# Pre-norm attention plus FP8-rounded linear block, software-pipelined over 16 batches in raw Bass with hand-placed semaphores

A Trainium2 kernel in raw Bass, reviewed for correctness before it was run.

## The reference

~~~python
import numpy as np
import jax
import jax.numpy as jnp
def _softmax(x, axis=-1):
    return jax.nn.softmax(x, axis=axis)
def _gelu(x):
    return jax.nn.gelu(x, approximate=True)
def _silu(x):
    return jax.nn.silu(x)
def _sigmoid(x):
    return jax.nn.sigmoid(x)
def _layernorm(x, axis=-1, eps=1e-05):
    m = jnp.mean(x, axis=axis, keepdims=True)
    v = jnp.var(x, axis=axis, keepdims=True)
    return (x - m) / jnp.sqrt(v + eps)
def _scatter_add(tgt, idx, src, axis=0):
    return tgt.at[idx].add(src)
def _segment_sum(src, seg, n):
    return jax.ops.segment_sum(src, seg, n)
kernel_name = 'mk_seq_preln_d1_jaxref_r4_85e362'
def setup_inputs(seed: int=0):
    np.random.seed(seed)
    _w = jnp.asarray
    def _L0_attn_setup():
        import jax, jax.numpy as jnp
        import numpy as np
        B, S, D, H = (2, 512, 256, 16)
        HD = D // H
        key = jax.random.key(seed)
        ks = jax.random.split(key, 5)
        return {'x': jax.random.normal(ks[0], (B, S, D), dtype=jnp.float32), 'qkv_w': jax.random.normal(ks[1], (3 * D, D), dtype=jnp.float32) * (1.0 / np.sqrt(D)), 'qkv_b': jax.random.normal(ks[2], (3 * D,), dtype=jnp.float32) * 0.02, 'proj_w': jax.random.normal(ks[3], (D, D), dtype=jnp.float32) * (1.0 / np.sqrt(D)), 'proj_b': jax.random.normal(ks[4], (D,), dtype=jnp.float32) * 0.02}
    _L0_attn_in = _L0_attn_setup()
    def _L0_ffn_setup():
        import jax, jax.numpy as jnp
        import numpy as np
        FP8_MAX = 448.0
        key = jax.random.key(seed)
        k_x, k_w, k_b = jax.random.split(key, 3)
        B, S, IN, OUT = (4, 2048, 256, 256)
        x = jax.random.normal(k_x, (B, S, IN), dtype=jnp.float32)
        w_fp32 = jax.random.normal(k_w, (OUT, IN), dtype=jnp.float32)
        weight_fp8 = w_fp32.astype(jnp.float8_e4m3fn).astype(jnp.float32)
        bias = jax.random.normal(k_b, (OUT,), dtype=jnp.float32)
        input_scale = jnp.ones((1,), dtype=jnp.float32)
        weight_scale = jnp.ones((1,), dtype=jnp.float32)
        return {'x': x, 'weight_fp8': weight_fp8, 'bias': bias, 'input_scale': input_scale, 'weight_scale': weight_scale}
    _L0_ffn_in = _L0_ffn_setup()
    _d = {'L0_attn_x': _L0_attn_in['x'], 'L0_attn_qkv_w': _L0_attn_in['qkv_w'], 'L0_attn_qkv_b': _L0_attn_in['qkv_b'], 'L0_attn_proj_w': _L0_attn_in['proj_w'], 'L0_attn_proj_b': _L0_attn_in['proj_b'], 'L0_ffn_weight_fp8': _L0_ffn_in['weight_fp8'], 'L0_ffn_bias': _L0_ffn_in['bias'], 'L0_ffn_input_scale': _L0_ffn_in['input_scale'], 'L0_ffn_weight_scale': _L0_ffn_in['weight_scale']}
    _x0 = _d['L0_attn_x']
    _d['L0_attn_x'] = jax.random.normal(jax.random.fold_in(jax.random.key(seed), 1), (16, 512, 256), dtype=_x0.dtype)
    del _x0
    return _d
def reference(L0_attn_x, L0_attn_qkv_w, L0_attn_qkv_b, L0_attn_proj_w, L0_attn_proj_b, L0_ffn_weight_fp8, L0_ffn_bias, L0_ffn_input_scale, L0_ffn_weight_scale):
    def _L0_attn_ref(x, qkv_w, qkv_b, proj_w, proj_b):
        import jax, jax.numpy as jnp
        import numpy as np
        B, S, D, H = (2, 512, 256, 16)
        HD = D // H
        b, s, d = x.shape
        qkv = jnp.einsum('bsd,ed->bse', x, qkv_w) + qkv_b
        qkv = qkv.reshape(b, s, 3, H, HD)
        q = jnp.transpose(qkv[:, :, 0], (0, 2, 1, 3))
        k = jnp.transpose(qkv[:, :, 1], (0, 2, 1, 3))
        v = jnp.transpose(qkv[:, :, 2], (0, 2, 1, 3))
        scale = 1.0 / jnp.sqrt(jnp.asarray(HD, dtype=x.dtype))
        scores = jnp.einsum('bhqe,bhke->bhqk', q, k) * scale
        attn = jax.nn.softmax(scores, axis=-1)
        out = jnp.einsum('bhqk,bhke->bhqe', attn, v)
        out = jnp.transpose(out, (0, 2, 1, 3)).reshape(b, s, d)
        out = jnp.einsum('bsd,ed->bse', out, proj_w) + proj_b
        return out
    def _L0_ffn_ref(x, weight_fp8, bias, input_scale, weight_scale):
        import jax, jax.numpy as jnp
        import numpy as np
        FP8_MAX = 448.0
        x_q = jnp.clip(x / input_scale, -FP8_MAX, FP8_MAX)
        x_dq = x_q.astype(jnp.float8_e4m3fn).astype(x.dtype) * input_scale
        w_dq = weight_fp8 * weight_scale
        out = jnp.einsum('bsi,oi->bso', x_dq, w_dq) + bias
        return out
    x = L0_attn_x
    x = x + _L0_attn_ref(_layernorm(x, axis=-1), L0_attn_qkv_w, L0_attn_qkv_b, L0_attn_proj_w, L0_attn_proj_b)
    x = x + _L0_ffn_ref(_layernorm(x, axis=-1), L0_ffn_weight_fp8, L0_ffn_bias, L0_ffn_input_scale, L0_ffn_weight_scale)
    return x
_drawn_inputs = setup_inputs
def setup_inputs(seed=0):
    import zlib
    import numpy as np
    out = dict(_drawn_inputs(seed))
    spreads = {}
    factors = {}
    for name, (base, spread) in spreads.items():
        noise = np.random.default_rng([zlib.crc32(name.encode()), seed]).standard_normal(out[name].shape)
        drawn = base * np.exp(spread * noise) if base else spread * noise
        out[name] = jnp.asarray(drawn.astype(out[name].dtype))
    for name, factor in factors.items():
        out[name] = (out[name] * factor).astype(out[name].dtype)
    return out
~~~

## The kernel

A first version; none has passed the check yet.

The kernel computes layernorm, 16-head attention with projection and residual, then a second layernorm, e4m3 rounding and a linear layer with residual, for 16 batches. Each batch is spread over four pipeline slots of 32 steps, and the five engines follow static job tables, with the middle ten slots in a `Fori` of two slots per trip. Q and K are split into three bf16 parts stacked along the contraction, so bf16 matmuls give near-fp32 scores. The row maximum is subtracted through three extra contraction rows, and the softmax denominator comes from ones columns in `vt`.

~~~python
from contextlib import ExitStack
import concourse.bass as bass
from concourse import mybir
F32 = mybir.dt.float32
BF16 = mybir.dt.bfloat16
U32 = mybir.dt.uint32
ALU = mybir.AluOpType
ACT = mybir.ActivationFunctionType
AX_X = mybir.AxisListType.X
P = 128
B, S, D, H = 16, 512, 256, 16
HD = D // H
SCALE = float(HD) ** -0.5
EPS = 1e-5
NJ = S // P
NC = D // P
HT = P // HD
NT = H // HT
Q_PARTS = [0, 0, 1, 0, 2, 1]
K_PARTS = [0, 1, 0, 2, 0, 1]
KR = HD * len(Q_PARTS)
KM = KR + 3
VW = 32
FP8_MAX = 448.0
FP8_MIN_NORMAL = 2.0 ** -6
FP8_ROUND = 1.5 * 2.0 ** 20
EXPONENT = 0x7F800000
STEPS = 32
UNITS = STEPS // 4
NS = H * NJ
NSLOT = B + 3
LOOP_FROM, LOOP_TO = 4, 14
PE_JOBS = {1: ("max_t1", 2), 4: ("v0", 1), 6: ("v1", 1), 7: ("xt0", 0), 8: ("xt1", 0),
           9: ("proj0", 3), 11: ("proj1", 3), 12: ("qk0", 0), 14: ("qk1", 0), 17: ("max_t0", 1),
           19: ("qk2", 0), 21: ("qk3", 0), 24: ("xq", 3), 26: ("lin0", 3), 28: ("lin1", 3)}
ACT_JOBS = {8: [("xt0", 0)], 9: [("xt1", 0)], 13: [("qk0", 0)], 15: [("qk1", 0)],
            20: [("qk2", 0)], 22: [("qk3", 0)], 25: [("xq", 3)]}
DVE_JOBS = {0: [("ln1", 0)], 2: [("max_t1", 2)], 4: [("out3", 3)], 5: [("v0", 1)], 7: [("v1", 1)],
            10: [("proj0", 3)], 12: [("proj1", 3), ("ln2", 3)], 13: [("out0", 2), ("qk0", 0)],
            15: [("qk1", 0)], 18: [("max_t0", 1), ("round", 3)], 20: [("out1", 2), ("qk2", 0)],
            22: [("qk3", 0)], 27: [("lin0", 3)], 28: [("out2", 2)], 29: [("lin1", 3)]}
POOL_JOBS = [("ln1", 0), ("residual", 3), ("split0", 0), ("ln2", 3), ("split1", 0),
             ("linbias", 3), ("round", 3), ("split2", 0), ("split3", 0)]
SP_JOBS = [("load", -1), ("rows1", 2), ("reload", 2), ("stack0", 0), ("rows0", 1), ("store", 3),
           ("stack1", 0)]
def block_kernel(nc, x, qkv_wT, qkv_b, qk_bT, proj_wT, proj_b, lin_wT, lin_b, in_scale, w_scale, eye, out):
    x_d = x.rearrange("b (p j) d -> b p j d", j=NJ)
    out_d = out.rearrange("b (p j) d -> b p j d", j=NJ)
    with ExitStack() as ctx:
        def sb(name, shape, dt=F32):
            return ctx.enter_context(nc.sbuf_tensor(name, shape, dt))
        def ps(name, shape):
            return ctx.enter_context(nc.psum_tensor(name, shape, F32))
        def sem(name):
            return ctx.enter_context(nc.semaphore(name))
        wqkv = sb("wqkv", [P, NC, 3 * D])
        wproj = sb("wproj", [P, NC, D])
        wlin = sb("wlin", [P, NC, D])
        wlin_rest = sb("wlin_rest", [P, NC, D])
        wlin_p = sb("wlin_p", [P, 3, NC, D], BF16)
        b_qk = sb("b_qk", [P, 2 * NT])
        b_v = sb("b_v", [P, D])
        b_proj = sb("b_proj", [P, D])
        b_lin = sb("b_lin", [P, D])
        s_in = sb("s_in", [P, 1])
        s_w = sb("s_w", [P, 1])
        s_inv = sb("s_inv", [P, 1])
        ident = sb("ident", [P, P])
        ident_b = sb("ident_b", [P, P], BF16)
        half_neg = sb("half_neg", [P, NJ])
        xin = [sb(f"xin{i}", [P, NJ, D]) for i in range(2)]
        st1 = sb("st1", [P, NJ, 6])
        mv1 = sb("mv1", [P, NJ, 2])
        nm1 = sb("nm1", [P, NJ])
        ve1 = sb("ve1", [P, NJ])
        rs1 = sb("rs1", [P, NJ])
        xn = sb("xn", [P, NJ, D])
        xnT = sb("xnT", [P, NC, S])
        parts = sb("parts", [P, 2 * NT, 3, S], BF16)
        rest = sb("rest", [P, 2, S])
        qs = [sb(f"qs{i}", [P, H, S], BF16) for i in range(2)]
        ks = [sb(f"ks{i}", [P, H, S], BF16) for i in range(2)]
        vt = [sb(f"vt{i}", [P, NJ, H, VW]) for i in range(2)]
        mx = sb("mx", [P, NT, HT * NJ])
        nmax = sb("nmax", [HT * NJ, NT, 3, P], BF16)
        nmax_r = sb("nmax_r", [HT * NJ, P])
        pt = [sb(f"pt{i}", [P, 4, 2, S]) for i in range(2)]
        ot = sb("ot", [P, S // 32, 32])
        rden = sb("rden", [P, S // 32])
        on = sb("on", [P, S // 32, 32])
        oT = sb("oT", [P, NT, S])
        xres = sb("xres", [P, NJ, D])
        h = sb("h", [P, NJ, D])
        hb = sb("hb", [P, NJ, D])
        st2 = sb("st2", [P, NJ, 6])
        mv2 = sb("mv2", [P, NJ, 2])
        nm2 = sb("nm2", [P, NJ])
        ve2 = sb("ve2", [P, NJ])
        rs2 = sb("rs2", [P, NJ])
        hn = sb("hn", [P, NJ, D])
        cr = sb("cr", [P, NJ, D])
        hq = sb("hq", [P, NJ, D], BF16)
        hqT = sb("hqT", [P, NC, S], BF16)
        y = sb("y", [P, NJ, D])
        ps_t = ps("ps_t", [P, 2, 2, S])
        ps_s = ps("ps_s", [P, 2, S])
        ps_o = ps("ps_o", [P, S])
        ps_m = ps("ps_m", [P, S])
        consts = sem("consts")
        const_v = sem("const_v")
        ones = sem("ones")
        x_in = [sem(f"x_in{i}") for i in range(2)]
        xr_in = sem("xr_in")
        stacked = [[sem(f"stacked{t}{i}") for i in range(2)] for t in range(NT)]
        rows_in = [sem(f"rows_in{t}") for t in range(NT)]
        stored = sem("stored")
        met = sem("met")
        xt_done = sem("xt_done")
        qk_done = sem("qk_done")
        v_done = sem("v_done")
        s_done = sem("s_done")
        mt_done = sem("mt_done")
        st_done = sem("st_done")
        pv_done = sem("pv_done")
        proj_done = sem("proj_done")
        xq_done = sem("xq_done")
        lin_done = sem("lin_done")
        xnT_ready = sem("xnT_ready")
        part1 = sem("part1")
        exp_done = sem("exp_done")
        hqT_ready = sem("hqT_ready")
        ln1_sums = sem("ln1_sums")
        ln1_mv = sem("ln1_mv")
        ln1_ready = sem("ln1_ready")
        ln2_sums = sem("ln2_sums")
        ln2_mv = sem("ln2_mv")
        ln2_ready = sem("ln2_ready")
        rest_ready = sem("rest_ready")
        v_ready = sem("v_ready")
        max_done = sem("max_done")
        nmax_split = sem("nmax_split")
        ot_ready = sem("ot_ready")
        rden_ready = sem("rden_ready")
        on_ready = sem("on_ready")
        oT_ready = sem("oT_ready")
        h_ready = sem("h_ready")
        clipped = sem("clipped")
        pow2 = sem("pow2")
        round_c = sem("round_c")
        y_ready = sem("y_ready")
        half_set = sem("half_set")
        rs1_ready = sem("rs1_ready")
        xn_ready = sem("xn_ready")
        part2 = sem("part2")
        part3 = sem("part3")
        res_ready = sem("res_ready")
        rs2_pow = sem("rs2_pow")
        rs2_ready = sem("rs2_ready")
        hn_ready = sem("hn_ready")
        hb_ready = sem("hb_ready")
        sum_c = sem("sum_c")
        hq_ready = sem("hq_ready")
        def wait(eng, s, per, b, n):
            value = b * per + n
            if isinstance(value, int) and value <= 0:
                return
            eng.wait_ge(s, value)
        def run_slots(eng, slot):
            def present(u):
                return lambda behind: 0 <= u - behind < B
            for u in range(LOOP_FROM):
                slot(u, u % 2, present(u))
            with eng.Fori(0, (LOOP_TO - LOOP_FROM) // 2) as i:
                for half in range(2):
                    slot(i * 2 + (LOOP_FROM + half), half, lambda behind: True)
            for u in range(LOOP_TO, NSLOT):
                slot(u, u % 2, present(u))
        block = ctx.enter_context(nc.Block())
        @block.sync
        def _(sp):
            sp.dma_start(xin[0][:], x_d[0]).then_inc(x_in[0], 16)
            for dst, src in ((wqkv[:], qkv_wT.rearrange("(c p) e -> p c e", p=P)),
                             (ident[:], eye), (b_qk[:], qk_bT),
                             (b_v[:], qkv_b[2 * D:3 * D].partition_broadcast(P)),
                             (wproj[:], proj_wT.rearrange("(c p) e -> p c e", p=P)),
                             (wlin[:], lin_wT.rearrange("(c p) e -> p c e", p=P)),
                             (b_proj[:], proj_b.partition_broadcast(P)),
                             (b_lin[:], lin_b.partition_broadcast(P)),
                             (s_in[:], in_scale.partition_broadcast(P)),
                             (s_w[:], w_scale.partition_broadcast(P))):
                sp.dma_start(dst, src).then_inc(consts, 16)
            def settled():
                sp.sem_inc(met, 1)
            def load(b, par):
                wait(sp, xn_ready, 1, b, -1)
                settled()
                sp.dma_start(xin[par][:], x_d[bass.ds(b, 1)].rearrange("a p j d -> (a p) j d")).then_inc(x_in[par], 16)
            def reload(b, par):
                wait(sp, h_ready, 2, b, 0)
                settled()
                sp.dma_start(xres[:], x_d[bass.ds(b, 1)].rearrange("a p j d -> (a p) j d")).then_inc(xr_in, 16)
            def stack(b, par, t):
                wait(sp, part3, 4, b, 2 * t + 2)
                settled()
                wait(sp, st_done, STEPS, b, (t + 1) * STEPS // 2 - 2 * STEPS)
                settled()
                for r, (pq, pk) in enumerate(zip(Q_PARTS, K_PARTS)):
                    rows = slice(HD * r, HD * (r + 1))
                    for dst, src in ((qs, parts[:, 2 * t, pq, :]), (ks, parts[:, 2 * t + 1, pk, :])):
                        sp.dma_start(dst[par][rows, HT * t:HT * (t + 1), :], src).then_inc(stacked[t][par], 16)
            def rows(b, par, t):
                wait(sp, nmax_split, 8, b, 4 * t + 4)
                settled()
                for i in range(3):
                    sp.dma_start(qs[par][KR + i:KR + i + 1, HT * t:HT * (t + 1), :],
                                 nmax[:, t, i, :]).then_inc(rows_in[t], 16)
            def store(b, par):
                wait(sp, y_ready, 2, b, 2)
                settled()
                sp.dma_start(out_d[bass.ds(b, 1)].rearrange("a p j d -> (a p) j d"), y[:]).then_inc(stored, 16)
            def slot(u, par, present):
                for job, behind in SP_JOBS:
                    if not present(behind):
                        continue
                    b, bp = u - behind, (par + behind) % 2
                    if job == "load":
                        load(b, bp)
                    elif job == "reload":
                        reload(b, bp)
                    elif job == "store":
                        store(b, bp)
                    elif job[:-1] == "stack":
                        stack(b, bp, int(job[-1]))
                    else:
                        rows(b, bp, int(job[-1]))
            run_slots(sp, slot)
            sp.wait_ge(stored, 16 * B)
        @block.tensor
        def _(pe):
            def bank_free(job, b):
                if job in ("max_t0", "max_t1"):
                    wait(pe, nmax_split, 8, b, 4 * int(job[-1]) + 2)
                elif job in ("v0", "v1"):
                    wait(pe, v_ready, 2, b, int(job[-1]) + 1)
                elif job in ("xt0", "xt1"):
                    wait(pe, xnT_ready, 2, b, int(job[-1]) + 1)
                elif job in ("proj0", "proj1"):
                    wait(pe, h_ready, 2, b, int(job[-1]) + 1)
                elif job == "xq":
                    wait(pe, hqT_ready, 1, b, 1)
                elif job in ("lin0", "lin1"):
                    wait(pe, y_ready, 2, b, int(job[-1]) + 1)
                else:
                    wait(pe, rest_ready, 4, b, int(job[-1]) + 1)
            def job_xt(b, c):
                wait(pe, xn_ready, 1, b, 1)
                for j in range(NJ):
                    last = nc.tensor.transpose(ps_m[:, j * P:(j + 1) * P], xn[:, j, c * P:(c + 1) * P], ident[:])
                last.then_inc(xt_done, 1)
            def job_qk(b, n):
                if n == 0:
                    wait(pe, xnT_ready, 2, b, 2)
                first = (n % 2) * D + (n // 2) * P
                for c in range(NC):
                    last = nc.tensor.matmul(ps_m[:], wqkv[:, c, first:first + P], xnT[:, c, :],
                                            start=(c == 0), stop=(c == NC - 1))
                last.then_inc(qk_done, 1)
            def job_v(b, half):
                for j in range(2):
                    tok = slice((2 * half + j) * P, (2 * half + j + 1) * P)
                    for c in range(NC):
                        last = nc.tensor.matmul(ps_m[:, j * D:(j + 1) * D], xnT[:, c, tok], wqkv[:, c, 2 * D:3 * D],
                                                start=(c == 0), stop=(c == NC - 1))
                last.then_inc(v_done, 1)
            def job_max_t(b, t):
                wait(pe, max_done, NS, b, (t + 1) * NS // 2)
                nc.tensor.transpose(ps_m[0:HT * NJ, 0:P], mx[:, t, :], ident[:]).then_inc(mt_done, 1)
            def job_proj(b, half):
                if half == 0:
                    wait(pe, oT_ready, NT, b, NT)
                for j in range(2):
                    tok = slice((2 * half + j) * P, (2 * half + j + 1) * P)
                    for t in range(NT):
                        last = nc.tensor.matmul(ps_m[:, j * D:(j + 1) * D], oT[:, t, tok], wproj[:, t, :],
                                                start=(t == 0), stop=(t == NT - 1))
                last.then_inc(proj_done, 1)
            def job_xq(b):
                wait(pe, hq_ready, 1, b, 1)
                psb = ps_m[:].bitcast(BF16)
                for c in range(NC):
                    for j in range(NJ):
                        last = nc.tensor.transpose(psb[:, c * S + j * P:c * S + (j + 1) * P],
                                                   hq[:, j, c * P:(c + 1) * P], ident_b[:])
                last.then_inc(xq_done, 1)
            def job_lin(b, half):
                if half == 0:
                    wait(pe, hqT_ready, 1, b, 1)
                for j in range(2):
                    tok = slice((2 * half + j) * P, (2 * half + j + 1) * P)
                    for c in range(NC):
                        for part in range(3):
                            last = nc.tensor.matmul(ps_m[:, j * D:(j + 1) * D], hqT[:, c, tok], wlin_p[:, part, c, :],
                                                    start=(c == 0 and part == 0),
                                                    stop=(c == NC - 1 and part == 2))
                last.then_inc(lin_done, 1)
            def job(name, b):
                if name == "xq":
                    job_xq(b)
                elif name[:-1] == "max_t":
                    job_max_t(b, int(name[-1]))
                elif name[:-1] == "xt":
                    job_xt(b, int(name[-1]))
                elif name[:-1] == "qk":
                    job_qk(b, int(name[-1]))
                elif name[:-1] == "v":
                    job_v(b, int(name[-1]))
                elif name[:-1] == "proj":
                    job_proj(b, int(name[-1]))
                else:
                    job_lin(b, int(name[-1]))
            def scores_t(b, par, s):
                n, i = s // 4, s % 4
                t, odd, kp = n // 4, n // 2 % 2, n % 2
                head = HT * t + 2 * i + odd
                if s in (0, STEPS // 2):
                    wait(pe, rows_in[t], 48, b, 48)
                wait(pe, exp_done, STEPS, b, s - 1)
                for a in range(2):
                    keys = slice((2 * kp + a) * P, (2 * kp + a + 1) * P)
                    last = nc.tensor.matmul(ps_t[:, s % 2, a, :], ks[par][0:KM, head, keys], qs[par][0:KM, head, :],
                                            start=True, stop=True)
                last.then_inc(st_done, 1)
            def scores(b, par, s):
                head = s // 2
                if s in (0, STEPS // 2):
                    t = s // (STEPS // 2)
                    wait(pe, stacked[t][par], 96, b - par, 192)
                for j in range(2 * (s % 2), 2 * (s % 2) + 2):
                    wait(pe, max_done, NS, b, head * NJ + j - 1)
                    nc.tensor.matmul(ps_s[:, j % 2, :], qs[par][0:KR, head, j * P:(j + 1) * P],
                                     ks[par][0:KR, head, :], start=True, stop=True).then_inc(s_done, 1)
            def values(b, par, n, a):
                t, odd, kp = n // 4, n // 2 % 2, n % 2
                if a == 0:
                    if n == 0:
                        wait(pe, v_ready, 2, b, 2)
                    wait(pe, exp_done, STEPS, b, 4 * n + 4)
                    if kp == 0:
                        wait(pe, ot_ready, 4, b, n // 2)
                for i in range(4):
                    head = HT * t + 2 * i + odd
                    last = nc.tensor.matmul(ps_o[32 * i:32 * i + VW, :], vt[par][:, 2 * kp + a, head, :],
                                            pt[n % 2][:, i, a, :], start=(kp == 0 and a == 0),
                                            stop=(kp == 1 and a == 1))
                if a == 1:
                    last.then_inc(pv_done, 1)
            before = [None]
            def slot(u, par, present):
                for s in range(STEPS):
                    if present(2):
                        scores_t(u - 2, par, s)
                    if present(1):
                        scores(u - 1, 1 - par, s)
                    name, behind = PE_JOBS.get(s, (None, 0))
                    if name and present(behind):
                        if before[0]:
                            prev, slots_ago, prev_behind = before[0]
                            bank_free(prev, u - slots_ago - prev_behind)
                        job(name, u - behind)
                        before[0] = (name, 0, behind)
                    if s % 2:
                        n = s // 4 - 1
                        if n >= 0 and present(2):
                            values(u - 2, par, n, s // 2 % 2)
                        if n < 0 and present(3):
                            values(u - 3, 1 - par, UNITS - 1, s // 2 % 2)
                if before[0]:
                    name, slots_ago, behind = before[0]
                    before[0] = (name, slots_ago + 1, behind)
            pe.wait_ge(consts, 160)
            pe.wait_ge(const_v, 6)
            run_slots(pe, slot)
        @block.scalar
        def _(act):
            def exps(b, s):
                n, i = s // 4, s % 4
                wait(act, st_done, STEPS, b, s + 1)
                if i == 0:
                    wait(act, pv_done, UNITS, b, n - 1)
                nc.scalar.activation(pt[n % 2][:, i, :, :], ps_t[:, s % 2, :, :], ACT.Exp,
                                     scale=SCALE).then_inc(exp_done, 1)
            def job(name, b):
                n = int(name[-1]) if name[-1].isdigit() else 0
                if name[:-1] == "xt":
                    wait(act, xt_done, 2, b, n + 1)
                    wait(act, v_done, 2, b, 0)
                    nc.scalar.copy(xnT[:, n, :], ps_m[:]).then_inc(xnT_ready, 1)
                elif name[:-1] == "qk":
                    wait(act, qk_done, 4, b, n + 1)
                    t = n // 2
                    wait_stacked(act, b, t)
                    nc.scalar.activation(parts[:, n, 0, :], ps_m[:], ACT.Identity,
                                         bias=b_qk[:, (n % 2) * NT + t:(n % 2) * NT + t + 1]).then_inc(part1, 1)
                else:
                    wait(act, xq_done, 1, b, 1)
                    wait(act, lin_done, 2, b, 0)
                    nc.scalar.copy(hqT[:].rearrange("p c n -> p (c n)"), ps_m[:].bitcast(BF16)).then_inc(hqT_ready, 1)
            parity = [0]
            def wait_stacked(eng, b, t):
                par = 1 - parity[0]
                wait(eng, stacked[t][par], 96, b - 1 - par, 192)
            def slot(u, par, present):
                parity[0] = par
                for s in range(STEPS):
                    if present(2):
                        exps(u - 2, s)
                    for name, behind in ACT_JOBS.get(s, ()):
                        if present(behind):
                            job(name, u - behind)
            act.wait_ge(consts, 160)
            run_slots(act, slot)
        @block.vector
        def _(dve):
            dve.memset(ks[0][96:KM, :, :], 1.0).then_inc(ones, 1)
            dve.memset(ks[1][96:KM, :, :], 1.0).then_inc(ones, 1)
            dve.memset(vt[0][:], 1.0).then_inc(ones, 1)
            dve.memset(vt[1][:], 1.0).then_inc(ones, 1)
            dve.memset(half_neg[:], -0.5).then_inc(half_set, 1)
            dve.wait_ge(ones, 4)
            dve.wait_ge(consts, 160)
            dve.tensor_copy(ident_b[:], ident[:]).then_inc(const_v, 1)
            dve.reciprocal(s_inv[:], s_in[:]).then_inc(const_v, 1)
            dve.tensor_scalar(wlin_rest[:], wlin[:], s_w[:, 0:1], None, ALU.mult).then_inc(const_v, 1)
            dve.wait_ge(const_v, 3)
            dve.tensor_copy(wlin_p[:, 0], wlin_rest[:]).then_inc(const_v, 1)
            dve.wait_ge(const_v, 4)
            dve.tensor_tensor(wlin[:], wlin_rest[:], wlin_p[:, 0], ALU.subtract).then_inc(const_v, 1)
            dve.wait_ge(const_v, 5)
            dve.tensor_copy(wlin_p[:, 1], wlin[:]).then_inc(ones, 1)
            dve.wait_ge(ones, 5)
            dve.tensor_tensor(wlin_p[:, 2], wlin[:], wlin_p[:, 1], ALU.subtract).then_inc(const_v, 1)
            def maxima(b, s):
                head = s // 2
                t = head // HT
                if s in (0, STEPS // 2):
                    wait(dve, mt_done, NT, b, t + 1 - NT)
                for j in range(2 * (s % 2), 2 * (s % 2) + 2):
                    wait(dve, s_done, NS, b, head * NJ + j + 1)
                    col = (head % HT) * NJ + j
                    dve.tensor_reduce(mx[:, t, col:col + 1], ps_s[:, j % 2, :], AX_X, ALU.max).then_inc(max_done, 1)
            def statistics(b, src, st, mv, nm, ve, sums, aggr, ready):
                for j in range(NJ):
                    dve.bn_stats(st[:, j, :], src[:, j, :]).then_inc(sums, 1)
                for j in range(NJ):
                    wait(dve, sums, NJ, b, j + 1)
                    dve.sem_inc(met, 1)
                    dve.bn_aggr(mv[:, j, :], st[:, j, :]).then_inc(aggr, 1)
                wait(dve, aggr, NJ, b, NJ)
                dve.tensor_scalar(nm[:], mv[:, :, 0], -1.0, None, ALU.mult).then_inc(ready, 1)
                dve.tensor_scalar(ve[:], mv[:, :, 1], EPS, None, ALU.add).then_inc(ready, 1)
            def job(name, b, par):
                n = int(name[-1]) if name[-1].isdigit() else 0
                if name == "ln1":
                    wait(dve, x_in[par], 8, b - par, 16)
                    wait(dve, xn_ready, 1, b, 0)
                    statistics(b, xin[par], st1, mv1, nm1, ve1, ln1_sums, ln1_mv, ln1_ready)
                elif name[:-1] == "max_t":
                    wait(dve, mt_done, NT, b, n + 1)
                    wait(dve, rows_in[n], 48, b, 0)
                    mT = ps_m[0:HT * NJ, 0:P]
                    dve.tensor_scalar(nmax[:, n, 0, :], mT, -1.0, None, ALU.mult).then_inc(nmax_split, 1)
                    wait(dve, nmax_split, 8, b, 4 * n + 1)
                    dve.scalar_tensor_tensor(out=nmax_r[:], in0=mT, scalar=-1.0, in1=nmax[:, n, 0, :],
                                             op0=ALU.mult, op1=ALU.subtract).then_inc(nmax_split, 1)
                    wait(dve, nmax_split, 8, b, 4 * n + 2)
                    dve.tensor_copy(nmax[:, n, 1, :], nmax_r[:]).then_inc(nmax_split, 1)
                    wait(dve, nmax_split, 8, b, 4 * n + 3)
                    dve.tensor_tensor(nmax[:, n, 2, :], nmax_r[:], nmax[:, n, 1, :],
                                      ALU.subtract).then_inc(nmax_split, 1)
                elif name[:-1] == "v":
                    wait(dve, v_done, 2, b, n + 1)
                    wait(dve, pv_done, UNITS, b, -UNITS)
                    dve.tensor_tensor(
                        vt[par][:, 2 * n:2 * n + 2, :, 0:HD],
                        ps_m[:].rearrange("p (j h e) -> p j h e", j=2, h=H),
                        b_v[:].rearrange("p (h e) -> p h e", h=H).unsqueeze(1).to_broadcast([P, 2, H, HD]),
                        ALU.add).then_inc(v_ready, 1)
                elif name[:-1] == "qk":
                    wait(dve, part1, 4, b, n + 1)
                    wait(dve, part3, 4, b, n - 1)
                    col = (n % 2) * NT + n // 2
                    dve.scalar_tensor_tensor(out=rest[:, n % 2, :], in0=ps_m[:], scalar=b_qk[:, col:col + 1],
                                             in1=parts[:, n, 0, :], op0=ALU.add,
                                             op1=ALU.subtract).then_inc(rest_ready, 1)
                elif name[:-1] == "out":
                    wait(dve, pv_done, UNITS, b, 2 * n + 2)
                    wait(dve, on_ready, 4, b, n)
                    dve.transpose(ot[:].rearrange("p a c -> p (a c)"), ps_o[:]).then_inc(ot_ready, 1)
                    wait(dve, ot_ready, 4, b, n + 1)
                    dve.reciprocal(rden[:], ot[:, :, HD]).then_inc(rden_ready, 1)
                    wait(dve, rden_ready, 4, b, n + 1)
                    if n % 2 == 0:
                        wait(dve, oT_ready, NT, b, n // 2)
                    half = slice(HD * (n % 2), HD * (n % 2) + HD)
                    dve.tensor_tensor(on[:, :, half], ot[:, :, 0:HD],
                                      rden[:].unsqueeze(2).to_broadcast([P, S // 32, HD]),
                                      ALU.mult).then_inc(on_ready, 1)
                    if n % 2:
                        wait(dve, on_ready, 4, b, n + 1)
                        wait(dve, proj_done, 2, b, 0)
                        dve.transpose(oT[:, n // 2, :], on[:].rearrange("p a c -> p (a c)")).then_inc(oT_ready, 1)
                elif name[:-1] == "proj":
                    wait(dve, proj_done, 2, b, n + 1)
                    wait(dve, res_ready, 1, b, 1)
                    wait(dve, hb_ready, 1, b, 0)
                    tok = slice(2 * n, 2 * n + 2)
                    dve.tensor_tensor(h[:, tok, :].rearrange("p j d -> p (j d)"), ps_m[:],
                                      xres[:, tok, :].rearrange("p j d -> p (j d)"), ALU.add).then_inc(h_ready, 1)
                elif name == "ln2":
                    wait(dve, h_ready, 2, b, 2)
                    wait(dve, hn_ready, 1, b, 0)
                    statistics(b, h, st2, mv2, nm2, ve2, ln2_sums, ln2_mv, ln2_ready)
                elif name == "round":
                    wait(dve, hn_ready, 1, b, 1)
                    dve.tensor_scalar(hn[:], hn[:], FP8_MAX, -FP8_MAX, ALU.min, ALU.max).then_inc(clipped, 1)
                    wait(dve, clipped, 1, b, 1)
                    dve.tensor_scalar(cr[:].bitcast(U32), hn[:].bitcast(U32), EXPONENT, None,
                                      ALU.bitwise_and).then_inc(pow2, 1)
                    wait(dve, pow2, 1, b, 1)
                    dve.tensor_scalar(cr[:], cr[:], FP8_MIN_NORMAL, FP8_ROUND, ALU.max, ALU.mult).then_inc(round_c, 1)
                else:
                    wait(dve, lin_done, 2, b, n + 1)
                    wait(dve, hb_ready, 1, b, 1)
                    wait(dve, stored, 16, b, 0)
                    tok = slice(2 * n, 2 * n + 2)
                    dve.scalar_tensor_tensor(out=y[:, tok, :].rearrange("p j d -> p (j d)"), in0=ps_m[:],
                                             scalar=s_in[:, 0:1], in1=hb[:, tok, :].rearrange("p j d -> p (j d)"),
                                             op0=ALU.mult, op1=ALU.add).then_inc(y_ready, 1)
            def slot(u, par, present):
                for s in range(STEPS):
                    if present(1):
                        maxima(u - 1, s)
                    for name, behind in DVE_JOBS.get(s, ()):
                        if present(behind):
                            job(name, u - behind, (par + behind) % 2)
            run_slots(dve, slot)
        @block.gpsimd
        def _(pool):
            def normalise(b, src, dst, nm, rs, ready):
                for j in range(NJ):
                    last = pool.tensor_scalar(dst[:, j, :], src[:, j, :], nm[:, j:j + 1], rs[:, j:j + 1],
                                              ALU.add, ALU.mult)
                last.then_inc(ready, 1)
            def settled():
                pool.sem_inc(met, 1)
            def job(name, b, par):
                if name == "ln1":
                    wait(pool, ln1_ready, 2, b, 2)
                    pool.tensor_tensor(rs1[:], ve1[:], half_neg[:], ALU.pow).then_inc(rs1_ready, 1)
                    wait(pool, rs1_ready, 1, b, 1)
                    wait(pool, xt_done, 2, b, 0)
                    settled()
                    normalise(b, xin[par], xn, nm1, rs1, xn_ready)
                elif name == "residual":
                    wait(pool, xr_in, 16, b, 16)
                    pool.tensor_tensor(xres[:], xres[:], b_proj[:].unsqueeze(1).to_broadcast([P, NJ, D]),
                                       ALU.add).then_inc(res_ready, 1)
                elif name[:-1] == "split":
                    n = int(name[-1])
                    wait(pool, rest_ready, 4, b, n + 1)
                    other = 1 - par
                    wait(pool, stacked[n // 2][other], 96, b - 1 - other, 192)
                    settled()
                    pool.tensor_scalar(parts[:, n, 1, :], rest[:, n % 2, :], 1.0, 0.0, ALU.mult,
                                       ALU.add).then_inc(part2, 1)
                    wait(pool, part2, 4, b, n + 1)
                    pool.tensor_tensor(parts[:, n, 2, :], rest[:, n % 2, :], parts[:, n, 1, :],
                                       ALU.subtract).then_inc(part3, 1)
                elif name == "ln2":
                    wait(pool, ln2_ready, 2, b, 2)
                    pool.tensor_tensor(rs2[:], ve2[:], half_neg[:], ALU.pow).then_inc(rs2_pow, 1)
                    wait(pool, rs2_pow, 1, b, 1)
                    settled()
                    pool.tensor_scalar(rs2[:], rs2[:], s_inv[:, 0:1], 0.0, ALU.mult, ALU.add).then_inc(rs2_ready, 1)
                    wait(pool, rs2_ready, 1, b, 1)
                    settled()
                    normalise(b, h, hn, nm2, rs2, hn_ready)
                elif name == "linbias":
                    wait(pool, h_ready, 2, b, 2)
                    wait(pool, y_ready, 2, b, 0)
                    pool.tensor_tensor(hb[:], h[:], b_lin[:].unsqueeze(1).to_broadcast([P, NJ, D]),
                                       ALU.add).then_inc(hb_ready, 1)
                else:
                    wait(pool, round_c, 1, b, 1)
                    pool.tensor_tensor(hn[:], hn[:], cr[:], ALU.add).then_inc(sum_c, 1)
                    wait(pool, sum_c, 1, b, 1)
                    wait(pool, xq_done, 1, b, 0)
                    pool.tensor_tensor(hq[:], hn[:], cr[:], ALU.subtract).then_inc(hq_ready, 1)
            def slot(u, par, present):
                for name, behind in POOL_JOBS:
                    if present(behind):
                        job(name, u - behind, (par + behind) % 2)
            pool.wait_ge(half_set, 1)
            pool.wait_ge(const_v, 6)
            run_slots(pool, slot)
def kernel(L0_attn_x, L0_attn_qkv_w, L0_attn_qkv_b, L0_attn_proj_w, L0_attn_proj_b,
           L0_ffn_weight_fp8, L0_ffn_bias, L0_ffn_input_scale, L0_ffn_weight_scale):
    import numpy as np
    import concourse.bacc as bacc
    from concourse.bass_utils import run_bass_kernel_spmd
    order = np.arange(2 * D).reshape(2 * NT, HT, HD).transpose(0, 2, 1).reshape(-1)
    order = np.concatenate([order, np.arange(2 * D, 3 * D)])
    a = {k: np.asarray(v) for k, v in dict(
        x=L0_attn_x, qkv_wT=np.asarray(L0_attn_qkv_w)[order].T, qkv_b=L0_attn_qkv_b,
        qk_bT=np.asarray(L0_attn_qkv_b)[order[:2 * D]].reshape(2 * NT, P).T,
        proj_wT=np.asarray(L0_attn_proj_w).T, proj_b=L0_attn_proj_b,
        lin_wT=np.asarray(L0_ffn_weight_fp8).T, lin_b=L0_ffn_bias,
        in_scale=L0_ffn_input_scale, w_scale=L0_ffn_weight_scale,
        eye=np.eye(P, dtype=np.float32)).items()}
    nc = bacc.Bacc("TRN2", target_bir_lowering=False, num_devices=1)
    arrays = {f"in_{k}": np.ascontiguousarray(v) for k, v in a.items()}
    args = [nc.dram_tensor(k, v.shape, mybir.dt.from_np(v.dtype), kind="ExternalInput").ap()
            for k, v in arrays.items()]
    out = nc.dram_tensor("out_0", (B, S, D), F32, kind="ExternalOutput").ap()
    block_kernel(nc, *args, out)
    r = run_bass_kernel_spmd(nc, [arrays], core_ids=[0])
    return r.results[0]["out_0"]
~~~

## The check

The check is the build for the chip, then a run in the instruction-level simulator with its race detector on. The run must end, and the outputs must be finite and agree with the reference within bounds. The ways it can end:

A. it passes
B. a data race: two accesses to the same memory (SBUF, PSUM or DRAM) that nothing orders, a PSUM bank conflict among them
C. a semaphore race: a wait that different increments can meet, or an increment or clear that is not ordered with a wait and can change what the wait sees
D. deadlock or hang: instructions wait on each other for ever, whether the build finds the cycle, the simulator stops, or the run times out
E. NaN or inf turns up in an output or on the way
F. wrong values: finite, but they differ from the reference by more than the check allows
G. a read of memory that was never written or still holds another tile's data, or an access out of bounds
H. the build refuses the kernel: no space, an operand or instruction that the hardware rules do not allow, or a check of the builder such as low-precision accumulation
I. the chip stops the program with an error

## The review, before the run

**Space.** SBUF adds up to about 201.5 KiB per partition. The Trainium skill's SBUF page gives about 208 KiB usable, so it fits. PSUM is 4+2+1+1 = 8 banks.

**`ps_m`, shared by 15 jobs.** Before each job, `bank_free(prev, u - slots_ago - prev_behind)` waits for the last reader of the previous one.
- For qk that is `rest_ready`, which follows the ACT read through `part1`.
- For max_t it is `8b+4t+2`, after the two DVE ops that read `mT`.
- The carry between slots holds at the loop edges: slot 14 waits for lin1 of batch 10.

**Other PSUM.**
- `ps_t`: step s waits `exp_done >= 32b+s-1`, which is exp s-2. Safe.
- `ps_s`: score k waits `max_done >= 64b+k-1`. Safe.
- `ps_o`: a group starts after `ot_ready >= 4b+n//2`. Its four heads use separate quadrants. The skill's PSUM page makes the zero region bank × quadrant, so the four `start` flags do not clear one another.

**`qs`/`ks`, reused every second batch.**
- `stack` waits `st_done >= 32(b-2)+16(t+1)`, so every `scores_t` of that half is finished. The earlier `scores` reads precede it on PE.
- `rows` writes partitions 96–98 later on the same SP stream, so it inherits that wait.
- The ones rows of `ks` are disjoint from the DMAs and covered by `const_v` 6.

**`parts`.** ACT and Pool wait for all 192 increments of batch b-1. SP waits `part3`, which follows `part1` through DVE and Pool. `rest[:, n%2]` waits `part3 >= 4b+n-1`, which is split n-2.

**Other reuse.**
- `pt`: `pv_done >= 8b+n-1` is unit n-2.
- `vt`: `pv_done >= 8(b-1)` is batch b-2.
- `xin`: load b waits `xn_ready >= b-1`.
- `xnT`: waits `v_done >= 2b`.
- `oT`, `h`, `hb`, `cr`, `hq`, `hqT` and `y` each have a matching wait or a chain through Pool order, and `hn` has a chain of waits from `hq_ready` through PE and DVE back to Pool's wait on `ln2_ready`.
- Dependent ops on DVE and Pool have their own waits, such as `part2`, `sum_c` and `on_ready`.

**DMA semaphores.** Every wait is for a full total: 160, 192, 48 or 16. The next DMAs on the same semaphore are issued only after the earlier waits have passed. `met` has three incrementing engines but no waiter.

**Deadlock.**
- SP puts `rows1(u-2)` before `stack0(u)`, which needs step 15 of slot u. PE needs `rows_in[1]` only at step 16.
- `values` n=2 at step 13 needs `out0` at DVE step 13. The scores for that step are already issued.
- Pool's split0, ln2, split1 and round take their inputs from DVE steps 13, 12, 15 and 18, and DVE first needs Pool's ln2 at step 18.
- Besides the bank wait for qk3's reader, `xq` at step 24 needs only Pool's `round`.
- Non-positive waits in the first slots are skipped. The tail drops absent jobs consistently.

**Layout.**
- `order` makes partition = e·8 + head, so [128,512] flattens into [16,8,512].
- `nmax` rows are head·4+j, which flatten to j·128+p, the token order of `xnT`.
- The blockwise transpose back gives partition 32i+16·odd+e, the head-major order `proj_wT` expects.

**Numerics.** The six part products cover fp32 to about 2^-24. `1.5·2^20·2^e` has ulp 2^(e-3), which is e4m3 rounding, and the 2^-6 floor handles subnormals. A few rounding ties may flip, with small effect. All `ps_o` rows are written because `VW` is 32 and `vt` was filled with ones.

**Least trust.** The `stack` and `rows` DMAs have source and destination patterns of different shapes. Each keeps partitions in dim 0, as the skill's DMA page requires, but the builder must accept the mismatch without splitting the partition dim. Next come the uint32 mask immediate, Pool `pow`, and fp32 matmuls writing at partition 96. No ordering gap was found.

A 0.53, B 0.10, C 0.06, D 0.06, E 0.02, F 0.07, G 0.03, H 0.12, I 0.01

Forecast: A

## The result

The version passed the check.

## Why

No run of a variant is shown, so the slips below are reasoned and not run.

**`ps_m`.** One bank serves 15 PE jobs per slot. Before each job `bank_free(prev, u - slots_ago - prev_behind)` waits for the previous job's last reader.
- For qk, ACT reads first and DVE second. DVE starts after `wait(dve, part1, 4, b, n + 1)`, so `rest_ready` covers both. Waiting on `part1` alone would let PE write under the DVE read.
- For max_t, two DVE ops read `mT`, hence `4 * int(job[-1]) + 2`. With `+ 1`, qk2 could overwrite max_t0's `mT` during the second read. After max_t1, v0 is also held by the step 4 scores, whose `max_done` waits need DVE's step 3.

**The carry through `Fori`.** The body is traced once, so `before[0]` must be the same on entry and after every trip. Slot 3 is the first in which batch 0 reaches lin1, and it leaves `("lin1", 1, 3)`. Each later slot of the loop leaves the same. `LOOP_FROM` 4 also makes every `behind` up to 3 valid. The loop covers slots 4 to 13, whose batches run from 1 to 14, and its even start keeps `half` equal to the slot's parity.

**`qs` and `ks`.** Stack of batch b waits `st_done` for 32(b-2)+16(t+1). That frees the buffer of the same parity, and PE reaches the count in slot b itself. With `- STEPS` instead, SP would need scores_t of batch b-1, which runs in slot b+1. There PE stops at `scores_t(u - 2, par, 0)` on `rows_in[0]`, because SP has not yet issued `rows0` of batch b-1, which comes after this stack in `SP_JOBS`, so both would stay blocked. With `- 3 * STEPS` the DMA could overwrite operands still to be read.

**DMA counts.** Twelve DMAs of 16 give 192 per half and batch, and each parity has its own semaphore. ACT and Pool wait for batch b-1's full count before rewriting `parts`. Stack of b waits `part3`, so its DMAs start only after the earlier ones have landed. `wait(dve, rows_in[n], 48, b, 0)` does the same for `nmax`.

**`vt`, `pt` and `ps_o`.**
- Unit 7 of batch u-3 runs in steps 1 and 3 of slot u. `wait(dve, pv_done, UNITS, b, -UNITS)` holds v of batch u-1, of the same parity, until then.
- `pt` has two buffers, and `UNITS, b, n - 1` waits for unit n-2.
- Unit 2's first matmul at step 13 waits for `ot_ready` from out0 in DVE step 13. DVE gets there because PE issues that step's `scores` first.

**Layout and numbers.**
- `order` places a feature at partition e·8 + head, so a [128, 512] source fills [16, 8, 512] in flat order.
- The out job returns partition 32i + 16·odd + e, which equals 16·(2i + odd) + e, the row order of `proj_wT`.
- The maximum comes from the same six part products as the exponent's scores, so exponents stay near or below zero.
- The ones columns of `vt` give the denominator and, with the 16 columns of V, fill all 32 rows of each quadrant of `ps_o`.
- `FP8_ROUND` times the exponent has an ulp of 2^(e-3), which is e4m3's step. The floor at 2^-6 covers subnormals.

**Not settled.** The pass does not show the margin to the bounds, which waits are redundant, or whether rounding ties flipped. `met` is incremented by three engines and never waited on. What those increments do for the check cannot be told, since no version without them is shown.

## On a chip

The simulator pass leaves open how accurate `ACT.Exp` and Pool's `ALU.pow` are on silicon, and whether the real timing of DMAs and engines brings out anything the race detector does not model. This rests on the code, which uses both functions and orders its engines against one another by hand-placed semaphores; nothing shown is a chip run.

## The review in hindsight

The forecast was right. What decided it was following each reused buffer to its last reader with numbers. Examples are `32(b-2)+16(t+1)` for `qs`/`ks`, `8b+4t+2` for the two readers of `mT`, and `8(b-1)` for `vt`. The deadlock part also compared step numbers across engines, such as `values` n=2 against `out0` at step 13.

One argument was thin. For the carry the review says it "holds at the loop edges" and works out only the exit, slot 14. The entry matters as much, because the body is traced once. That slot 3 already leaves lin1 as the last job can be read from `PE_JOBS` and `LOOP_FROM`, and the review does not say so.

The place given least trust, the `stack` and `rows` DMAs with source and destination of different shapes, was accepted by the build and moved the data correctly. The 0.12 on H fits that and the operand forms named beside it. It was fair caution, since no printed line settles what the builder accepts.

## What to carry to other kernels

In a hand-synchronised pipeline, list for each reused buffer or bank every reader of the old contents, and check that the wait names the last reader's count rather than an earlier reader's, and that readers on other engines are ordered before that one or have a wait of their own. When Python state feeds a hardware loop traced once, check that it is the same on entry and after each trip. For DMA semaphores, check that every wait is for a full total and that the next DMAs on the same semaphore start only after that total has been reached. For each wait that guards reuse, also check that the awaited work does not itself need the new data.
